# A change to a kernel

A Trainium2 kernel in raw Bass. Each change is traced through the code before it is run; then its result is given, and at the end why.

## The inputs

From the reference program:

~~~python
kernel_name = 'mk_seq_postln_d2_jaxref_r8_af3cf1'
~~~

The reference program's inputs, by name, type and shape:

~~~text
L0_attn_hidden_states: float32 [2, 1024, 128]
L0_attn_in_proj_w: float32 [512, 128]
L0_attn_conv_w: float32 [256, 4]
L0_attn_conv_b: float32 [256]
L0_attn_out_proj_w: float32 [128, 256]
L0_attn_log_dt: float32 [256]
L0_attn_A_re: float32 [256, 16]
L0_attn_A_im: float32 [256, 16]
L0_attn_C_re: float32 [256, 16]
L0_attn_C_im: float32 [256, 16]
L0_attn_D_skip: float32 [256]
L0_ffn_router_w: float32 [128, 64]
L0_ffn_router_b: float32 [64]
L0_ffn_w1: float32 [64, 128, 32]
L0_ffn_b1: float32 [64, 32]
L0_ffn_w2: float32 [64, 32, 128]
L0_ffn_b2: float32 [64, 128]
L0_ffn_sw1: float32 [2, 128, 256]
L0_ffn_sb1: float32 [2, 256]
L0_ffn_sw2: float32 [2, 256, 128]
L0_ffn_sb2: float32 [2, 128]
L1_attn_norm1_w: float32 [128]
L1_attn_norm2_w: float32 [128]
L1_attn_g_wq: float32 [128, 128]
L1_attn_g_kv_down: float32 [128, 32]
L1_attn_g_k_up: float32 [32, 32]
L1_attn_g_v_up: float32 [32, 32]
L1_attn_g_wo: float32 [128, 128]
L1_attn_l_wq: float32 [128, 128]
L1_attn_l_wk: float32 [128, 32]
L1_attn_l_wv: float32 [128, 32]
L1_attn_l_wo: float32 [128, 128]
L1_ffn_Wr: float32 [128, 8]
L1_ffn_br: float32 [8]
L1_ffn_W1: float32 [8, 128, 512]
L1_ffn_W2: float32 [8, 512, 128]
~~~

## The kernel

This version passes the check below. Parts that the changes do not touch are left out, as marked.

~~~python
import numpy as np
from contextlib import ExitStack
import concourse.bass as bass
from concourse import mybir
B, L, DM = 2, 1024, 128
T = B * L
CH = 512
NCH = T // CH
DIN, NST = 256, 16
MH = DIN // 128
Q = 32
NJ = L // Q
GC = 8
NG = MH * 32 // GC
E1, H1, ES, HS1 = 64, 32, 2, 256
KB1 = E1 * H1 // 128
KBS = ES * HS1 // 128
E2, FF2 = 8, 512
H, KVH, HD, LAT, WIN = 16, 4, 8, 32, 32
QL = 128 - WIN
NL = -(-L // QL)
LP = WIN + NL * QL
NQT = L // 128
NT = T // 128
AREA = 33000
EPS_LN, EPS_RMS = 1e-5, 1e-6
MAGIC = 12582912.0
TWO_PI = 6.283185
C1, C2 = 6.28125, 0.0019350051879882812
C3 = 2 * np.pi - C1 - C2
LOG_EXP = "natural_log_exp_and_others"
LOG2E, LN2H, LN2L = 1.4426950408889634, 0.693359375, -2.12194440e-4
K_Q31, K_MRE, K_MIM, K_LROW, K_JROW, K_SEL = 0, 1, 2, 3, 36, 68
K_MEAN, K_HEAD, K_DEN, K_ID, K_CAUS, K_BAND, K_N = 72, 200, 328, 456, 584, 712, 808
def constants():
# ... lines 36 to 44 left out
    c[:, K_MEAN:K_MEAN + 128] = 1.0 / 128
    c[:, K_HEAD:K_HEAD + 128] = (p[:, None] // HD == p[None] // HD) / HD
    c[:, K_DEN:K_DEN + 128] = p[:, None] == p[None] // 32 * 32 + HD
    c[:, K_ID:K_ID + 128] = np.eye(128)
    c[:, K_CAUS:K_CAUS + 128] = p[:, None] <= p[None]
# ... lines 50 to 52 left out
    for n, base in enumerate((1000000.0, 10000.0)):
        inv = 1.0 / np.float32(base) ** (np.arange(0, HD, 2, dtype=np.float32) / HD)
        ang = np.arange(L, dtype=np.float32)[:, None] * inv[None].astype(np.float32)
        cos, sin = np.cos(ang).T, np.sin(ang).T
        d = p % HD
        rope[n, 0] = cos[d // 2]
        rope[n, 1] = sin[d // 2] * np.where(d % 2 == 0, -1.0, 1.0)[:, None]
# ... lines 60 to 66 left out
    first = np.tile(np.arange(E2, 0, -1, dtype=np.float32), (128, NT))
# ... lines 68 to 72 left out
def lay_out(x):
# ... lines 74 to 104 left out
    for n in "gl":
        wq = x[f"L1_attn_{n}_wq"]
        a[f"{n}_q"] = np.concatenate([wq, wq[:, swap]], 1)
        wo = np.zeros((4, 32, 4, DM), np.float32)
        wo[:, :HD] = x[f"L1_attn_{n}_wo"].reshape(KVH, 4, HD, DM).transpose(0, 2, 1, 3)
        a[f"{n}_o"] = wo.reshape(128, -1)
    up, wk = x["L1_attn_g_k_up"], x["L1_attn_l_wk"]
# ... lines 112 to 115 left out
    a["r2_b"] = np.tile(x["L1_ffn_br"], (128, 1))
# ... lines 117 to 120 left out
def spread(ap, axis, n):
    dims = [list(d) for d in ap.ap]
    return bass.AP(tensor=ap.tensor, offset=ap.offset, ap=dims[:axis] + [[0, n]] + dims[axis:])
def build(nc, dram, out, stages=99):
    f32, f32r, bf16, i32 = (mybir.dt.float32, mybir.dt.float32r, mybir.dt.bfloat16, mybir.dt.int32)
    ALU, ACT, AX = mybir.AluOpType, mybir.ActivationFunctionType, mybir.AxisListType
    ADD, SUB, MUL = ALU.add, ALU.subtract, ALU.mult
    stack = ExitStack()
    def sem(name):
        return stack.enter_context(nc.semaphore(name))
    def sb(name, shape, dt=f32):
        return stack.enter_context(nc.sbuf_tensor(name, shape, dt))
    with stack:
        cst = sb("cst", [128, K_N])
        X = sb("X", [128, T])
# ... lines 136 to 138 left out
        wts = {name: sb("w_" + name, list(dram[name].shape)) for name in dram
               if name.split("_")[0] in ("r1", "m1", "norm", "g", "l", "r2", "sel2", "first")
               and name != "m1_w2"}
        two = [stack.enter_context(nc.psum_tensor(f"banks{i}", [128, 2, CH], f32)) for i in range(4)]
        bank = [two[i // 2][:, i % 2, :] for i in range(8)]
        eps = sb("eps", [128, 2])
        ssm_col = sb("ssm_col", [128, MH * 6])
        w_out = sb("w_out", [128, MH * 128])
        with nc.sbuf_tensor("arena", [128, AREA], f32) as arena:
            pass
        def place(at, *shape, dt=f32):
            n = int(np.prod(shape))
            words = n // (2 if dt == bf16 else 1)
            assert at + words <= AREA, (at, shape)
            v = arena[:, at:at + words]
            if dt != f32:
                v = v.bitcast(dt)
            names = "abcd"[:len(shape)]
            return v.rearrange(f"p ({' '.join(names)}) -> p {' '.join(names)}",
                               **{k: s for k, s in zip(names, shape)})
        def place_half(at, *shape):
            names = "abcd"[:len(shape)]
            n = int(np.prod(shape))
            assert at + n <= AREA and at % 8 == 0, (at, shape)
            with ExitStack() as here:
                if at:
                    here.enter_context(nc.sbuf_tensor(f"below_{len(halves)}", [128, at], f32))
                v = here.enter_context(nc.sbuf_tensor(f"half_{len(halves)}", [128, n], f32r))
                halves.append(v)
            return v[:, :].rearrange(f"p ({' '.join(names)}) -> p {' '.join(names)}",
                                     **{k: s for k, s in zip(names, shape)})
        halves = []
        def halve(eng, high, low, value, done):
            link(eng, eng.tensor_copy(high, value))
            eng.tensor_tensor(low, value, high.bitcast(f32), SUB).then_inc(done, 1)
        def product(pe, o, w, x, start, stop):
            (wh, wl), (xh, xl) = w, x
            pe.matmul(o, wh, xh, start=start, stop=False)
            pe.matmul(o, wh, xl, start=False, stop=False)
            return pe.matmul(o, wl, xh, start=False, stop=stop)
        def const(at, n, rows=128):
            return cst[0:rows, at:at + n]
        chain = {}
        def link(eng, ins):
            s = chain[eng.engine]
            s[1] += 1
            ins.then_inc(s[0], 1)
            eng.wait_ge(s[0], s[1])
# ... lines 187 to 197 left out
        def tok(c):
            return slice(c * CH, (c + 1) * CH)
        def xn_tok(c):
            return xn[:, c // 2, WIN + c % 2 * CH:WIN + (c % 2 + 1) * CH]
        def pe_norm(pe, k, rms):
            if not rms:
                for c in range(NCH):
                    pe.wait_ge(resid_ready, NCH * resid_index[k] + c + 1)
                    pe.matmul(bank[c][:, :], const(K_MEAN, 128), X[:, tok(c)], start=True, stop=True)\
                        .then_inc(mean_ready, 1)
            for c in range(NCH):
                pe.wait_ge(square_ready, NCH * k + c + 1)
                pe.matmul(bank[4 + c][:, :], const(K_MEAN, 128), sq[:, tok(c)], start=True, stop=True)\
                    .then_inc(var_ready, 1)
        def act_norm(act, k, rms):
# ... lines 213 to 223 left out
            for c in range(NCH):
                act.wait_ge(var_ready, NCH * k + c + 1)
                link(act, act.activation(y0[:, tok(c)], bank[4 + c][:, :], ACT.Ln,
                                         bias=eps[:, rms:rms + 1]))
                act.activation(y0[:, tok(c)], y0[:, tok(c)], ACT.Exp, scale=-0.5).then_inc(guess_ready, 1)
        def rsqrt_step(dve, guess, square, tmp, eps_value):
            link(dve, dve.scalar_tensor_tensor(tmp, guess, -0.5, guess, MUL, MUL))
            link(dve, dve.scalar_tensor_tensor(tmp, square, eps_value, tmp, ADD, MUL))
            link(dve, dve.scalar_tensor_tensor(guess, tmp, 1.5, guess, ADD, MUL))
# ... lines 233 to 258 left out
        EU = place(at, 64, 32); at += 2048
        EV = place(at, 64, 32); at += 2048
        F1 = place(at, 64, Q + 1); at += 64 * (Q + 1)
        F2 = place(at, 64, Q + 1); at += 64 * (Q + 1)
        TP = place(at, 64, Q); at += 2048
# ... lines 264 to 278 left out
        kd = nc.dram_tensor("taps", (4, 64, 64), f32, kind="Internal").ap()
# ... lines 280 to 317 left out
            def to_states(k):
                m, c0 = k // 4, GC * (k % 4)
                pe.wait_ge(xq_ready, m + 1)
                if k >= 2:
                    pe.wait_ge(uv_used, k - 1)
                for w, b0 in ((EU, 0), (EV, 2)):
                    for c in range(GC):
                        for g in range(4):
                            r = slice(32 * g, 32 * g + 32)
                            ins = pe.matmul(bank[b0 + k % 2][r, 64 * c:64 * c + 64], w[r, 32 * m + c0 + c, :],
                                            xq[r, m, :, c0 + c], start=True, stop=True)
                ins.then_inc(uv_ready, 1)
# ... lines 330 to 363 left out
        def lookup(act, n, dst, src, func, **kw):
            act.wait_ge(tables, n)
            act.activation(dst, src, func, **kw).then_inc(looked_up, 1)
        def act_ssm(act):
            for n in range(2 * MH * NCH):
                m, c = n // NCH, n % NCH
                act.wait_ge(xz_ready, n + 1)
                if m < MH:
                    d = xpad[:, m, c // 2, 3 + c % 2 * CH:3 + (c % 2 + 1) * CH]
                    if n == 0:
                        act.wait_ge(tables, 4)
                    act.activation(d, bank[n % 4][:, :], ACT.Copy).then_inc(xz_out, 1)
                else:
                    act.activation(sz[:, m - MH, tok(c)], bank[n % 4][:, :], ACT.Silu).then_inc(xz_out, 1)
# ... lines 378 to 399 left out
        def to_turns(dve, f, w, k):
            link(dve, dve.tensor_scalar(k, w, 1 / (2 * np.pi), MAGIC, MUL, ADD))
            link(dve, dve.tensor_scalar(k, k, MAGIC, None, SUB))
            for part in (C1, C2, C3):
                link(dve, dve.scalar_tensor_tensor(w, k, -part, w, MUL, ADD))
            return dve.tensor_scalar(f, w, 1 / (2 * np.pi), None, MUL)
        def wrap(dve, v, k):
            link(dve, dve.tensor_scalar(k, v, MAGIC, MAGIC, ADD, SUB))
            link(dve, dve.tensor_tensor(v, v, k, SUB))
# ... lines 409 to 449 left out
            def cmul(re, im, ar, ai, br, bi, conj):
                link(dve, dve.tensor_tensor(t1, ar, br, MUL))
                link(dve, dve.tensor_tensor(t2, ai, bi, MUL))
                link(dve, dve.tensor_tensor(re, t1, t2, ADD if conj else SUB))
                link(dve, dve.tensor_tensor(t1, ai, br, MUL))
                link(dve, dve.tensor_tensor(t2, ar, bi, MUL))
                link(dve, dve.tensor_tensor(im, t1, t2, SUB if conj else ADD))
# ... lines 457 to 502 left out
        def act_tables(act):
            a1, f1, v1 = (w[:, 0:1024].rearrange("p (c n) -> p c n", n=NST) for w in tmpw[:3])
            mag1, s1, h1 = (w[:, 1024:2048].rearrange("p (c n) -> p c n", n=NST) for w in tmpw[:3])
            lookup(act, 1, SN2, FR2, ACT.Sin, scale=TWO_PI)
            lookup(act, 1, SH2, FR2, ACT.Sin, scale=TWO_PI / 2)
            lookup(act, 3, s1, v1, ACT.Sin, scale=TWO_PI)
            lookup(act, 3, h1, v1, ACT.Sin, scale=TWO_PI / 2)
            lookup(act, 3, mag1, a1, ACT.Exp, scale=q31)
        def act_tables2(act):
            v2, m2, s2, h2 = (w.rearrange("p (c l) -> p c l", l=Q + 1) for w in tmpw)
            lookup(act, 6, m2, m2, ACT.Exp)
            lookup(act, 6, s2, v2, ACT.Sin, scale=TWO_PI)
            lookup(act, 6, h2, v2, ACT.Sin, scale=TWO_PI / 2)
            act.wait_ge(tables, 7)
            act.activation(cos_j, sin_j, ACT.Sin, scale=TWO_PI / 2).then_inc(looked_up, 1)
            act.wait_ge(looked_up, 9)
            act.activation(sin_j, sin_j, ACT.Sin, scale=TWO_PI).then_inc(looked_up, 1)
        def dve_ssm(dve):
            dve.wait_ge(taps_out, 16)
# ... lines 522 to 567 left out
        def act_ssm2(act):
            for n in range(MH * B):
                m, b = n // B, n % B
                act.wait_ge(conv_done, n + 1)
                o = u[:, m, L * b:L * b + L]
                act.activation(o, o, ACT.Silu, bias=ssm_col[:, 6 * m + 4:6 * m + 5]).then_inc(u_ready, 1)
            for k in range(NG):
                m, c0 = k // 4, GC * (k % 4)
                act.wait_ge(y_ready, k + 1)
                act.activation(ysb[:, m, :, c0:c0 + GC],
                               bank[4 + k % 2][:, :].rearrange("p (c t) -> p t c", c=GC), ACT.Copy).then_inc(y_copied, 1)
# ... lines 579 to 603 left out
        steps1 += [(c, kb) for c in (2, 3) for kb in shared + routed]
        before = [sum(kb < KB1 for c, kb in steps1[:n]) for n in range(len(steps1) + 1)]
        FIRST1 = 2 * KBS
        first_of = [steps1.index((c, KB1)) for c in range(NCH)]
# ... lines 608 to 617 left out
        def sp_moe1(sp):
            names = [n for n in wts]
            for n in names:
                sp.dma_start(wts[n][:, :], dram[n]).then_inc(m1_in, 16)
            sp.wait_ge(y_ready, NG)
            sp.dma_start(m1_w2, dram["m1_w2"].rearrange("p (a b) -> p a b", b=128)).then_inc(late_in, 16)
            sp.dma_start(sel1_f, dram["sel1"].rearrange("p (a b) -> p a b", b=128)).then_inc(late_in, 16)
        def pe_moe1(pe):
            pe.wait_ge(m1_in, 16 * len(wts))
            for t in range(NT):
                pe.wait_ge(normed, t // 4 + 1)
# ... lines 629 to 632 left out
            def turn(g):
                if g == 0:
                    pe.wait_ge(cw_ready, 1)
                if g >= 2:
                    pe.wait_ge(cwt_split, g - 1)
                for t in range(4 * g, 4 * g + 4):
                    ins = pe.transpose(bank[3 + g % 2][:, 128 * (t % 4):128 * (t % 4) + 128],
                                       cw2[:, t].rearrange("p a e -> p (a e)"), const(K_ID, 128))
                ins.then_inc(cwt_ready, 1)
# ... lines 642 to 662 left out
            def down(n):
                c, kb = steps1[n]
                if n == first_of[c] and c >= 2:
                    pe.wait_ge(resid_ready, NCH + c - 1)
                if n == 0:
# ... lines 668 to 675 left out
            for n in range(3):
                up(n)
            for n in range(len(steps1)):
                if n + 3 < len(steps1):
                    up(n + 3)
                down(n)
        def pool_moe1(pool):
            pool.wait_ge(m1_in, 16 * len(wts))
            pool.wait_ge(late_in, 32)
            w1 = m1_w1[:, :].rearrange("p (a b) -> p a b", b=128)
# ... lines 686 to 698 left out
        def low_half(eng, n):
            kb = steps1[n][1]
            if kb < KB1:
                eng.wait_ge(high_done, before[n] + 1)
            else:
                eng.wait_ge(silu_done, n + 1)
            if n >= 3:
                eng.wait_ge(down_done, n - 2)
            high, low = h_halves[n % 3]
            eng.tensor_tensor(low, (hidw if kb < KB1 else hid)[n % 3], high.bitcast(f32), SUB)\
                .then_inc(split_done, 1)
        def act_moe1(act):
            act.wait_ge(soft_in, 2)
            act.activation(logits, logits, ACT.Exp).then_inc(soft_out, 1)
            for n in range(len(steps1) + 1):
                if n < len(steps1):
                    c, kb = steps1[n]
                    act.wait_ge(up_ready, n + 1)
# ... lines 717 to 727 left out
                    ins.then_inc(silu_done, 1)
                if n >= 1 and steps1[n - 1][1] < KB1:
                    m = n - 1
                    act.wait_ge(scaled, before[m] + 1)
# ... lines 732 to 734 left out
        def dve_moe1(dve):
            dve.wait_ge(m1_in, 16 * len(wts))
            for h in range(2):
                dve.wait_ge(route_ready, h + 1)
# ... lines 739 to 765 left out
            def result(c):
                dve.wait_ge(m1_out, c + 1)
                dve.tensor_tensor(X[:, tok(c)], X[:, tok(c)], bank[6 + c % 2][:, :], ADD).then_inc(resid_ready, 1)
            N = len(steps1)
            for n in range(N + 5):
                if n < N and steps1[n][1] < KB1:
                    dve.wait_ge(silu_done, n + 1)
                    dve.wait_ge(spread_ready, before[n] + 1)
# ... lines 774 to 791 left out
        RING = 6
        probs = [work[:, 2 * CH * n:2 * CH * n + 2 * CH] for n in range(RING)]
        osb = [work[:, CH * n:CH * n + CH] for n in (12, 13)]
        onrm = [work[:, CH * n:CH * n + CH] for n in (14, 15)]
        rec, rec2 = [place(29440, CH), place(27136 + CH, CH)], place(27136, CH)
        q_dram = [nc.dram_tensor(f"q_parts{n}", (3, 128, T), bf16, kind="Internal").ap() for n in range(2)]
        k_dram = [nc.dram_tensor(f"k_parts{n}", (3, 32, T), bf16, kind="Internal").ap() for n in range(2)]
# ... lines 799 to 826 left out
            pool_core(pool)
        def pool_parts(pool, n):
            for i in range(NIT + 1):
                if i < NIT:
                    j = NIT * n + i
                    pool.wait_ge(high_ready, j + 1)
                    pool.tensor_tensor(rot[i], rot[i], parts[slot_of[j]][:, 0], SUB).then_inc(rest_ready, 1)
                if i >= 1:
                    j = NIT * n + i - 1
                    pool.wait_ge(mid_ready, j + 1)
                    pool.tensor_tensor(parts[slot_of[j]][:, 2], rot[i - 1], parts[slot_of[j]][:, 1], SUB)\
                        .then_inc(parts_ready, 1)
        scores_ready, exp_done, masked, pv_done, guessed = (
            sem(n) for n in ("scores_ready", "exp_done", "masked", "pv_done", "den_guessed"))
        masked_by_pool, den_read = sem("masked_by_pool"), sem("den_read")
        osb_ready, den_ready, on_ready, wo_ready, added = (
            sem(n) for n in ("osb_ready", "den_ready", "on_ready", "wo_ready", "added"))
        NIT = 1 + NCH
        sends = [KVH if i == 0 else 1 for i in range(NIT)] * 2
        slot_of = [j % 3 for j in range(2 * NIT)]
        def sent(j):
            return 16 * sum(sends[m] for m in range(j + 1) if slot_of[m] == slot_of[j])
        def item_banks(i):
            return [(4, 5), (2, 3), (0, 1), (2, 3), (0, 1)][i]
        def sp_attn(sp, n):
            if n == 0:
                sp.wait_ge(normed, 2 * NCH)
            else:
                sp.wait_ge(parts_ready, NIT)
            sp.dma_start(rope, dram["rope"][n]).then_inc(rope_in, 16)
            for i in range(NIT):
                j = NIT * n + i
                sp.wait_ge(parts_ready, j + 1)
                p = parts[slot_of[j]]
                if i == 0:
                    for c in range(NCH):
                        sp.dma_start(k_dram[n][:, :, tok(c)].rearrange("a r t -> r a t"), p[32 * c:32 * c + 32])\
                            .then_inc(parts_out[slot_of[j]], 16)
                else:
                    sp.dma_start(q_dram[n][:, :, tok(i - 1)].rearrange("a r t -> r a t"), p)\
                        .then_inc(parts_out[slot_of[j]], 16)
                if i in (2, 4):
                    b = i // 2 - 1
                    for m in range(NIT * n, j + 1):
                        sp.wait_ge(parts_out[slot_of[m]], sent(m))
                    sp.wait_ge(pads, b + 1)
                    if n == 1 and b == 0:
                        sp.wait_ge(pv_done, UG)
                    for a in range(3):
                        for c in range(3):
                            r = slice((3 * a + c) * HD, (3 * a + c) * HD + HD)
                            sp.dma_start(q9[b][r, :, 0:L], q_dram[n][c, :, L * b:L * b + L]
                                         .rearrange("(h d) t -> d h t", d=HD)).then_inc(in9[b], 16)
                            sp.dma_start(k9[b][r, :, WIN:WIN + L], k_dram[n][a, :, L * b:L * b + L]
                                         .rearrange("(h d) t -> d h t", d=HD)).then_inc(in9[b], 16)
        def v_tiles(n):
            return [(b, i) for b in range(B) for i in range(NL if n else NQT)]
        def pe_proj(pe, n):
            kv, q = (wts["g_kv"], wts["g_q"]) if n == 0 else (wts["l_kv"], wts["l_q"])
            for c in range(NCH):
                pe.wait_ge(normed, NCH * (2 + n) + c + 1)
                if n == 0:
                    if c >= 2:
                        pe.wait_ge(lat_copied, c - 1)
                    pe.matmul(bank[c % 2][0:LAT, :], wts["g_down"][:, :], xn_tok(c), start=True, stop=True)\
                        .then_inc(lat_ready, 1)
            if n == 0:
                pe.wait_ge(lat_copied, NCH)
            for t, (b, i) in enumerate(v_tiles(n)):
                l = lat[:, (NQT * b + i) * 128:(NQT * b + i) * 128 + 128] if n == 0 else xn[:, b, QL * i:QL * i + 128]
                ins = pe.matmul(bank[t // 16][:, 32 * (t % 16):32 * (t % 16) + 32], l, kv[:, 64:96],
                                start=True, stop=True)
            ins.then_inc(v_ready, 1)
            def project(i):
                j = NIT * n + i
                b0, b1 = item_banks(i)
                if i == 2:
                    pe.wait_ge(v_copied, n + 1)
                if i >= 3:
                    pe.wait_ge(rot_ready, j - 1)
                if i == 0:
                    for w, bk in ((0, b0), (32, b1)):
                        for c in range(NCH):
                            x = lat[:, tok(c)] if n == 0 else xn_tok(c)
                            ins = pe.matmul(bank[bk][32 * c:32 * c + 32, :], kv[:, w:w + 32], x, start=True, stop=True)
                else:
                    for w, bk in ((0, b0), (128, b1)):
                        ins = pe.matmul(bank[bk][:, :], q[:, w:w + 128], xn_tok(i - 1), start=True, stop=True)
                ins.then_inc(pr_ready, 1)
            def mean_square(i):
                j = NIT * n + i
                pe.wait_ge(rsq_ready, j + 1)
                if i >= 2:
                    pe.wait_ge(normed9, j - 1)
                pe.matmul(bank[6 + i % 2][:, :], const(K_HEAD, 128), rsq[i % 2], start=True, stop=True)\
                    .then_inc(ms_ready, 1)
            project(0)
            project(1)
            project(2)
            for i in range(NIT):
                mean_square(i)
                if i + 3 < NIT:
                    project(i + 3)
        def act_proj(act, n):
            if n == 0:
                for c in range(NCH):
                    act.wait_ge(lat_ready, c + 1)
                    act.activation(lat[:, tok(c)], bank[c % 2][0:LAT, :], ACT.Copy).then_inc(lat_copied, 1)
            def squares(i):
                j = NIT * n + i
                act.wait_ge(rot_ready, j + 1)
                if i >= 2:
                    act.wait_ge(ms_ready, j - 1)
                act.activation(rsq[i % 2], rot[i], ACT.Square).then_inc(rsq_ready, 1)
            def part(i, m):
                j = NIT * n + i
                act.wait_ge((normed9, rest_ready)[m], j + 1)
                if m == 0 and j >= 3:
                    act.wait_ge(parts_out[slot_of[j]], sent(j - 3))
                act.activation(parts[slot_of[j]][:, m], rot[i], ACT.Copy).then_inc((high_ready, mid_ready)[m], 1)
            squares(0)
            squares(1)
            for i in range(NIT + 2):
                if i < NIT:
                    j = NIT * n + i
                    act.wait_ge(ms_ready, j + 1)
                    if i >= 2:
                        act.wait_ge(normed9, j - 1)
                    link(act, act.activation(rgs[i % 2], bank[6 + i % 2][:, :], ACT.Ln, bias=eps[:, 1:2]))
                    act.activation(rgs[i % 2], rgs[i % 2], ACT.Exp, scale=-0.5).then_inc(gs_ready, 1)
                if i + 2 < NIT:
                    squares(i + 2)
                if 1 <= i <= NIT:
                    part(i - 1, 0)
                if i >= 2:
                    part(i - 2, 1)
        def dve_proj(dve, n):
            if n == 1:
                dve.wait_ge(pv_done, UG)
            link(dve, dve.memset(vt, 1.0))
            if n == 1:
                for b in range(B):
                    link(dve, dve.memset(vt[0:WIN, NL * b], 0.0))
            dve.wait_ge(v_ready, n + 1)
            nt = len(v_tiles(n))
            for t0 in range(0, nt, 16):
                m = min(16, nt - t0)
                ins = dve.tensor_copy(vt[:, t0:t0 + m, :, 0:HD], bank[t0 // 16][:, 0:32 * m]
                                      .rearrange("p (t k d) -> p t k d", k=KVH, d=HD))
            ins.then_inc(v_copied, 1)
            dve.wait_ge(rope_in, 16 * (n + 1))
            def rotate(i):
                j = NIT * n + i
                b0, b1 = item_banks(i)
                at = L if i == 0 else (i - 1) % 2 * CH
                dve.wait_ge(pr_ready, j + 1)
                if n:
                    dve.wait_ge(parts_ready, NIT)
                r = rot[i]
                link(dve, dve.tensor_tensor(r, bank[b0][:, :], rope[:, 0, at:at + CH], MUL))
                link(dve, dve.tensor_tensor(rot2, bank[b1][:, :], rope[:, 1, at:at + CH], MUL))
                dve.tensor_tensor(r, r, rot2, ADD).then_inc(rot_ready, 1)
            def finish(i):
                j = NIT * n + i
                r = rot[i]
                dve.wait_ge(gs_ready, j + 1)
                rsqrt_step(dve, rgs[i % 2], bank[6 + i % 2][:, :], rtm, EPS_RMS)
                dve.tensor_tensor(r, r, rgs[i % 2], MUL).then_inc(normed9, 1)
            rotate(0)
            rotate(1)
            for i in range(NIT):
                if i + 2 < NIT:
                    rotate(i + 2)
                finish(i)
        def tiles(n):
            if n == 0:
                return [(b, t, t + 1) for b in range(B) for t in range(NQT)]
            return [(b, t, 1) for b in range(B) for t in range(NL)]
        def units(n):
            return [(o, kt) for o, (b, t, nk) in enumerate(tiles(n)) for kt in range(nk)]
        UG, UL = len(units(0)), len(units(1))
        width = (128, QL)
        base_u, base_o = (0, UG), (0, len(tiles(0)))
        def ends(n):
            return {u: o for u, (o, kt) in enumerate(units(n)) if kt == tiles(n)[o][2] - 1}
        D_COPY, D_DEN, D_GUESS, D_NORM, D_OUT = 2, 3, 4, (3, 4), (6, 6)
        def wo_group(n, o):
            b, t, _ = tiles(n)[o]
            per = 4 if n == 0 else 5
            w = width[n]
            count = NQT if n == 0 else NL
            first = t // per * per
            full = t % per == per - 1 or t == count - 1
            g = sum(1 for m in range(o) if wo_full(n, m))
            return (t % per) * w, full, (L * b + first * w, min(L * b + (t + 1) * w, L * b + L)), g
        def wo_full(n, o):
            b, t, _ = tiles(n)[o]
            per = 4 if n == 0 else 5
            return t % per == per - 1 or t == (NQT if n == 0 else NL) - 1
        def pe_core(pe, n):
            U, E, TL, w = units(n), ends(n), tiles(n), width[n]
            wo = wts["g_o" if n == 0 else "l_o"]
            def scores(u, hp):
                o, kt = U[u]
                b, t, _ = TL[o]
                if hp == 0 and kt == 0 and t == 0:
                    pe.wait_ge(in9[b], 18 * 16 * (n + 1))
                if u == 0:
                    pe.wait_ge(parts_ready, NIT * (n + 1))
                else:
                    pe.wait_ge(exp_done, 2 * (base_u[n] + u) + hp - 1)
                k0 = WIN + 128 * kt if n == 0 else QL * t
                for kv in (2 * hp, 2 * hp + 1):
                    out_ = bank[kv][:, 0:4 * w].rearrange("p (h q) -> p h q", h=4)
                    ins = pe.matmul(out_, k9[b][:, kv, k0:k0 + 128],
                                    q9[b][:, 4 * kv:4 * kv + 4, w * t:w * t + w], start=True, stop=True)
                ins.then_inc(scores_ready, 1)
            def values(u):
                o, kt = U[u]
                b, t, nk = TL[o]
                if kt == nk - 1:
                    if n == 0:
                        pe.wait_ge(masked, 2 * (o + 1))
                    else:
                        pe.wait_ge(masked, 2 * base_o[n] + o + 1)
                        pe.wait_ge(masked_by_pool, o + 1)
                else:
                    pe.wait_ge(exp_done, 2 * (base_u[n] + u + 1))
                if kt == 0 and o >= 2:
                    pe.wait_ge(osb_ready, base_o[n] + o - 1)
                tile = (NQT if n == 0 else NL) * b + (kt if n == 0 else t)
                for kv in range(KVH):
                    p = probs[(2 * u + kv // 2) % RING]
                    ins = pe.matmul(bank[4 + o % 2][32 * kv:32 * kv + 32, 0:4 * w], vt[:, tile, kv, :],
                                    p[:, kv % 2 * CH:kv % 2 * CH + 4 * w], start=(kt == 0), stop=(kt == nk - 1))
                ins.then_inc(pv_done, 1)
            def denominators(o):
                pe.wait_ge(osb_ready, base_o[n] + o + 1)
                if o >= 1:
                    pe.wait_ge(den_read, base_o[n] + o)
                pe.matmul(bank[6][:, 0:4 * w], const(K_DEN, 128), osb[o % 2][:, 0:4 * w], start=True, stop=True)\
                    .then_inc(den_ready, 1)
            def outputs(o):
                at, full, cols, g = wo_group(n, o)
                pe.wait_ge(on_ready, base_o[n] + o + 1)
                if at == 0 and g >= 1:
                    if n == 0:
                        pe.wait_ge(resid_ready, NCH * 2 + g)
                    elif (g - 1) % 3 == 0:
                        pe.wait_ge(added, (g - 1) // 3 + 1)
                    else:
                        pe.wait_ge(resid_ready, NCH * 3 + (g - 1) // 3 * 2 + (g - 1) % 3)
                for h in range(4):
                    ins = pe.matmul(bank[7][:, at:at + w], wo[:, 128 * h:128 * h + 128],
                                    onrm[o % 2][:, w * h:w * h + w], start=(h == 0), stop=(h == 3))
                ins.then_inc(wo_ready, 1)
            scores(0, 0)
            scores(0, 1)
            for u in range(len(U) + D_OUT[n]):
                if u + 1 < len(U):
                    scores(u + 1, 0)
                if 1 <= u <= len(U):
                    values(u - 1)
                if u + 1 < len(U):
                    scores(u + 1, 1)
                if u - D_OUT[n] in E:
                    outputs(E[u - D_OUT[n]])
                if u - D_DEN in E:
                    denominators(E[u - D_DEN])
        def act_core(act, n):
            U, E, w = units(n), ends(n), width[n]
            for u in range(len(U) + D_GUESS):
                if n == 1 and u - D_GUESS in E:
                    o = E[u - D_GUESS]
                    r = rec[o % 2][:, 0:4 * w]
                    act.wait_ge(den_ready, base_o[n] + o + 1)
                    if o >= 2:
                        act.wait_ge(on_ready, base_o[n] + o - 1)
                    link(act, act.activation(r, bank[6][:, 0:4 * w], ACT.Ln))
                    act.activation(r, r, ACT.Exp, scale=-1.0).then_inc(guessed, 1)
                for hp in range(2 if u < len(U) else 0):
                    s = 2 * u + hp
                    act.wait_ge(scores_ready, 2 * base_u[n] + s + 1)
                    if s >= RING:
                        act.wait_ge(pv_done, base_u[n] + (s - RING) // 2 + 1)
                    p = probs[s % RING].rearrange("p (k c) -> p k c", k=2)[:, :, 0:4 * w]
                    act.activation(p, two[hp][:, :, 0:4 * w], ACT.Exp, scale=HD ** -0.5).then_inc(exp_done, 1)
                if u - D_COPY in E:
                    o = E[u - D_COPY]
                    act.wait_ge(pv_done, base_u[n] + u - D_COPY + 1)
                    if o >= 2:
                        act.wait_ge(on_ready, base_o[n] + o - 1)
                    act.activation(osb[o % 2][:, 0:4 * w], bank[4 + o % 2][:, 0:4 * w], ACT.Copy)\
                        .then_inc(osb_ready, 1)
        def core_mask(n):
            return spread(spread(const(K_CAUS, 128) if n == 0 else const(K_BAND, QL), 1, 4), 1, 2)
        def masked_part(s, w):
            return probs[s % RING].rearrange("p (k c) -> p k c", k=2)[:, :, 0:4 * w]\
                .rearrange("p k (h q) -> p k h q", h=4)
        def pool_core(pool):
            for u in range(UL):
                pool.wait_ge(exp_done, 2 * (UG + u) + 2)
                v = masked_part(2 * u + 1, width[1])
                pool.tensor_tensor(v, v, core_mask(1), MUL).then_inc(masked_by_pool, 1)
        def dve_core(dve, n):
            U, E, TL, w = units(n), ends(n), tiles(n), width[n]
            if n == 1:
                dve.wait_ge(parts_out[0], sent(max(j for j in range(2 * NIT) if slot_of[j] == 0)))
            mask, r2 = core_mask(n), rec2[:, 0:4 * w]
            def weigh(o, sign, r):
                if o >= 2:
                    dve.wait_ge(wo_ready, base_o[n] + o - 1)
                dve.scalar_tensor_tensor(onrm[o % 2][:, 0:4 * w], osb[o % 2][:, 0:4 * w], sign, r, MUL, MUL)\
                    .then_inc(on_ready, 1)
            for u in range(len(U) + D_OUT[n]):
                if n == 1 and u - D_NORM[n] in E:
                    o = E[u - D_NORM[n]]
                    r = rec[o % 2][:, 0:4 * w]
                    dve.wait_ge(guessed, o + 1)
                    if o >= 1:
                        dve.wait_ge(on_ready, base_o[n] + o)
                    dve.tensor_tensor(r2, bank[6][:, 0:4 * w], r, MUL).then_inc(den_read, 1)
                    dve.wait_ge(den_read, base_o[n] + o + 1)
                    link(dve, dve.scalar_tensor_tensor(r2, r2, 2.0, r, SUB, MUL))
                    weigh(o, -1.0, r2)
                if u < len(U) and u in E:
                    s = 2 * u
                    for hp in range(2 if n == 0 else 1):
                        dve.wait_ge(exp_done, 2 * base_u[n] + s + hp + 1)
                        v = masked_part(s + hp, w)
                        dve.tensor_tensor(v, v, mask, MUL).then_inc(masked, 1)
                if n == 0 and u - D_NORM[n] in E:
                    o = E[u - D_NORM[n]]
                    dve.wait_ge(den_ready, base_o[n] + o + 1)
                    if o >= 1:
                        dve.wait_ge(on_ready, base_o[n] + o)
                    dve.reciprocal(rec[0], bank[6][:, 0:4 * w]).then_inc(den_read, 1)
                    dve.wait_ge(den_read, base_o[n] + o + 1)
                    weigh(o, 1.0, rec[0])
                if u - D_OUT[n] in E:
                    o = E[u - D_OUT[n]]
                    at, full, (x0, x1), g = wo_group(n, o)
                    if full:
                        dve.wait_ge(wo_ready, base_o[n] + o + 1)
                        dve.wait_ge(x_kept if n == 0 else x_added, NCH)
                        ins = dve.tensor_tensor(X[:, x0:x1], X[:, x0:x1], bank[7][:, 0:x1 - x0], ADD)
                        ins.then_inc(resid_ready if n == 0 or g % 3 > 0 else added, 1)
        r2w, r2b, firstw, sel2f = wts["r2_w"], wts["r2_b"], wts["first"], wts["sel2"]
        m2_w1 = place(0, E2 * FF2)
        m2_w2 = place(E2 * FF2, E2 * 4, 128)
        D0 = 16896
        rt = place(D0, NT, E2)
        mk = place(D0 + 128, NT, E2)
        mk2 = place(D0 + 256, NT, 2 * E2)
        mrow = place(D0 + 512, 2, NT)
        mt = place(D0 + 1024, T)
        mtb = place(D0 + 3072, T, dt=bf16)
        selb = place(D0 + 4096, E2 + 1, 128, dt=bf16)
        pbx = place(D0 + 4864, T)
        ge = [work[:, 3 * T + CH * n:3 * T + CH * n + CH] for n in range(4)]
        up_halves = [place_half(D, E2 * FF2) for D in (2 * E2 * FF2, 0)]
        down_halves = [place_half(D, E2 * 4, 128) for D in (3 * E2 * FF2, E2 * FF2)]
        x2_halves = [[place_half(D0 + 6912 + CH * (2 * n + a), CH) for a in range(2)] for n in range(2)]
        xe = [[place_half(D0 + 8960 + CH * (2 * n + a), CH) for a in range(2)] for n in range(2)]
        g_halves = [[place_half(D0 + 11008 + CH * (2 * n + a), CH) for a in range(2)] for n in range(4)]
        w2_split, x2_split, gelu_split = (sem(n) for n in ("w_split_2", "x_split_2", "gelu_split"))
        route2_ready, sig_in, sig_out, mk_ready, mt_ready, mt_copied = (
            sem(n) for n in ("route2_ready", "sig_in", "sig_out", "mk_ready", "mt_ready", "mt_copied"))
        mb_ready, xe_ready, up2_ready, gelu_done, down2, m2_out, pb_ready, pb_copied = (
            sem(n) for n in ("mb_ready", "xe_ready", "up2_ready", "gelu_done", "down2", "m2_out", "pb_ready", "pb_copied"))
        KBE = FF2 // 128
        XFIRST = 5
        def sp_moe2(sp):
            sp.wait_ge(pv_done, UG + NL)
            sp.dma_start(m2_w1, dram["m2_w1"]).then_inc(m2_in, 16)
            sp.dma_start(m2_w2, dram["m2_w2"].rearrange("p (a b) -> p a b", b=128)).then_inc(m2_in, 16)
        def pe_moe2(pe):
            for t in range(NT):
                pe.wait_ge(normed, NCH * 4 + t // 4 + 1)
                ins = pe.matmul(bank[0][:, 8 * t:8 * t + 8], X[:, 128 * t:128 * t + 128], r2w[:, :],
                                start=True, stop=True)
            ins.then_inc(route2_ready, 1)
            pe.wait_ge(mk_ready, 1)
            for g in range(NCH):
                if g >= 2:
                    pe.wait_ge(mt_copied, g - 1)
                for t in range(4 * g, 4 * g + 4):
                    ins = pe.transpose(bank[1 + g % 2][0:16, 128 * (t % 4):128 * (t % 4) + 128], mk2[:, t], const(K_ID, 128))
                ins.then_inc(mt_ready, 1)
            pe.wait_ge(mt_copied, NCH)
            for c in range(NCH):
                if c >= 2:
                    pe.wait_ge(pb_copied, c - 1)
                pe.matmul(bank[1 + c % 2][:, :], sel2f[:, 128 * E2:128 * E2 + 128], mt[0:16, tok(c)],
                          start=True, stop=True).then_inc(pb_ready, 1)
            pe.wait_ge(pb_copied, NCH)
            pe.wait_ge(m2_in, 32)
            def masks(n):
                c, e = n // E2, n % E2
                if n >= 1:
                    pe.wait_ge(xe_ready, n)
                pe.matmul(bank[0][:, :], selb[0:16, e, :], mtb[0:16, tok(c)], start=True, stop=True)\
                    .then_inc(mb_ready, 1)
            def up(m):
                n, k = m // KBE, m % KBE
                e = n % E2
                pe.wait_ge(xe_ready, n + 1)
                if m >= 4:
                    pe.wait_ge(gelu_done, m - 3)
                pe.wait_ge(w2_split, 2 * e + 1)
                at = FF2 * e + 128 * k
                product(pe, bank[1 + m % 4][:, :], [w[:, at:at + 128] for w in up_halves], xe[n % 2],
                        True, True).then_inc(up2_ready, 1)
            def down(m):
                n, k = m // KBE, m % KBE
                c, e = n // E2, n % E2
                if e == 0 and k == 0 and c >= 2:
                    pe.wait_ge(resid_ready, NCH * 4 + c - 1)
                pe.wait_ge(gelu_split, m + 1)
                pe.wait_ge(w2_split, 2 * e + 2)
                product(pe, bank[6 + c % 2][:, :], [w[:, KBE * e + k, :] for w in down_halves], g_halves[m % 4],
                        e == 0 and k == 0, e == E2 - 1 and k == KBE - 1).then_inc(down2, 1)
            masks(0)
            masks(1)
            M = NCH * E2 * KBE
            for m in range(4):
                up(m)
            for m in range(M):
                if m + 4 < M:
                    up(m + 4)
                if m % KBE == 0 and m // KBE + 2 < NCH * E2:
                    masks(m // KBE + 2)
                down(m)
        def act_moe2(act):
            act.wait_ge(sig_in, 1)
            act.activation(rt, rt, ACT.Sigmoid).then_inc(sig_out, 1)
            for m in range(NCH * E2 * KBE):
                act.wait_ge(up2_ready, m + 1)
                if m >= 4:
                    act.wait_ge(down2, m - 3)
                act.activation(g_halves[m % 4][0], bank[1 + m % 4][:, :], ACT.Gelu)
                act.activation(ge[m % 4], bank[1 + m % 4][:, :], ACT.Gelu).then_inc(gelu_done, 1)
        def pool_moe2(pool):
            pool.wait_ge(m2_in, 32)
            pool.wait_ge(pv_done, UG + UL)
            def chunk(c):
                pool.wait_ge(normed, NCH * 4 + c + 1)
                if c >= 2:
                    pool.wait_ge(xe_ready, E2 * (c - 1))
                halve(pool, x2_halves[c % 2][0], x2_halves[c % 2][1], X[:, tok(c)], x2_split)
            for e in range(E2):
                w = slice(FF2 * e, FF2 * e + FF2)
                halve(pool, up_halves[0][:, w], up_halves[1][:, w], m2_w1[:, w], w2_split)
                w = slice(KBE * e, KBE * e + KBE)
                halve(pool, down_halves[0][:, w], down_halves[1][:, w], m2_w2[:, w], w2_split)
                if e >= XFIRST:
                    chunk(e - XFIRST)
            for c in range(E2 - XFIRST, NCH):
                chunk(c)
        def dve_moe2(dve):
            dve.wait_ge(route2_ready, 1)
            g = "p (t e) -> p t e"
            dve.tensor_tensor(rt, bank[0][:, 0:128].rearrange(g, e=E2), spread(r2b[:, :], 1, NT), ADD)\
                .then_inc(sig_in, 1)
            link(dve, dve.tensor_copy(selb[0:16], sel2f[:, :].rearrange("p (a b) -> p a b", b=128)))
            dve.wait_ge(sig_out, 1)
            link(dve, dve.tensor_reduce(mrow[:, 0], rt, AX.X, ALU.max))
            link(dve, dve.tensor_tensor(mk, rt, spread(mrow[:, 0], 2, E2), ALU.is_equal))
            link(dve, dve.tensor_tensor(mk, mk, firstw[:, :].rearrange(g, e=E2), MUL))
            link(dve, dve.tensor_reduce(mrow[:, 1], mk, AX.X, ALU.max))
            link(dve, dve.tensor_tensor(mk2[:, :, 0:E2], mk, spread(mrow[:, 1], 2, E2), ALU.is_equal))
            dve.tensor_tensor(mk2[:, :, E2:], mk2[:, :, 0:E2], spread(mrow[:, 0], 2, E2), MUL).then_inc(mk_ready, 1)
            for c in range(NCH):
                dve.wait_ge(mt_ready, c + 1)
                link(dve, dve.tensor_copy(mt[0:16, tok(c)], bank[1 + c % 2][0:16, :]))
                dve.tensor_copy(mtb[0:16, tok(c)], mt[0:16, tok(c)]).then_inc(mt_copied, 1)
            for c in range(NCH):
                dve.wait_ge(pb_ready, c + 1)
                dve.tensor_copy(pbx[:, tok(c)], bank[1 + c % 2][:, :]).then_inc(pb_copied, 1)
            def result(c):
                dve.wait_ge(m2_out_at(c)[0], m2_out_at(c)[1])
                t = pbx[:, tok(c)]
                link(dve, dve.tensor_tensor(t, t, bank[6 + c % 2][:, :], MUL))
                dve.tensor_tensor(X[:, tok(c)], X[:, tok(c)], t, ADD).then_inc(resid_ready, 1)
            def masked_tokens(n):
                c = n // E2
                dve.wait_ge(mb_ready, n + 1)
                dve.wait_ge(x2_split, c + 1)
                if n >= 2:
                    dve.wait_ge(up2_ready, KBE * (n - 1))
                for a in range(2):
                    ins = dve.tensor_tensor(xe[n % 2][a], x2_halves[c % 2][a].bitcast(f32), bank[0][:, :], MUL)
                ins.then_inc(xe_ready, 1)
            masked_tokens(0)
            masked_tokens(1)
            for m in range(NCH * E2 * KBE):
                dve.wait_ge(gelu_done, m + 1)
                if m >= 4:
                    dve.wait_ge(down2, m - 3)
                high, low = g_halves[m % 4]
                dve.tensor_tensor(low, ge[m % 4], high.bitcast(f32), SUB).then_inc(gelu_split, 1)
                n = m // KBE + 2
                if m % KBE == 1 and n < NCH * E2:
                    masked_tokens(n)
                if m % (KBE * E2) == KBE * 2 and m > KBE * E2:
                    result(m // (KBE * E2) - 1)
            result(NCH - 1)
        def m2_out_at(c):
            return down2, KBE * E2 * (c + 1)
        block = stack.enter_context(nc.Block())
        @block.sync
        def _(sp):
            sp_ssm(sp)
            n_norms = 1
            if stages >= 2:
                sp_moe1(sp)
# ... lines 1343 to 1356 left out
        def _(pool):
            if stages >= 2:
                pool_moe1(pool)
            if stages >= 3:
                pool_attn(pool)
            if stages >= 4:
                pool_moe2(pool)
# ... lines 1364 to 1415 left out
def kernel(**inputs):
    from concourse import bacc
    from concourse.bass_utils import run_bass_kernel_spmd
    nc = bacc.Bacc("TRN2", target_bir_lowering=False, num_devices=1)
    arrays = {"in_" + k: v for k, v in lay_out({k: np.asarray(v) for k, v in inputs.items()}).items()}
    dram = {k[3:]: nc.dram_tensor(k, v.shape, mybir.dt.from_np(v.dtype), kind="ExternalInput").ap()
            for k, v in arrays.items()}
    out = nc.dram_tensor("out", (DM, T), mybir.dt.float32, kind="ExternalOutput").ap()
    build(nc, dram, out)
    r = run_bass_kernel_spmd(nc, [arrays], core_ids=[0])
    return np.ascontiguousarray(np.asarray(r.results[0]["out"]).T).reshape(B, L, DM)
~~~

## The check

Each version is built for the chip and then run in the instruction-level simulator with its race detector on. The run must end, and the outputs must be finite and agree with the reference within bounds. A version can fail by a data race, a semaphore race, a deadlock, NaN or inf, wrong values, a read of memory that it has not written, or a refusal by the build. The simulator fills memory that was never written with NaN and refuses most reads of bytes that still belong to an earlier tile. The race detector takes semaphore waits and drains, with what follows from them, as order. Queue order serves between TensorE's matmuls and transposes, except in the row-tile case below; on another engine it does not order a compute instruction's write after an earlier compute instruction's read, whatever the distance. It also counts as data races, when nothing orders them, two engines on one PSUM bank and 32-partition quadrant, reads included; two matmuls from different row tiles of one tiling mode into one bank and quadrant; and two Pool instructions in which different Q7 cores both read or both write the same 16 partitions, the cores being counted from each operand's start partition. A wait on an engine's compute instruction covers its earlier compute instructions. Most reads of SBUF or PSUM bytes last written under another tensor's name are refused, padding included.

## Change 1, to the kernel above

~~~diff
--- before.py
+++ after.py
@@ -1009,7 +1009,8 @@
         base_u, base_o = (0, UG), (0, len(tiles(0)))
         def ends(n):
             return {u: o for u, (o, kt) in enumerate(units(n)) if kt == tiles(n)[o][2] - 1}
-        D_COPY, D_DEN, D_GUESS, D_NORM, D_OUT = 2, 3, 4, (3, 4), (6, 6)
+        D_VALUES, D_COPY, D_DEN, D_NORM, D_OUT = (1, 2), (2, 3), (3, 4), (3, 5), (6, 7)
+        D_GUESS = 5
         def wo_group(n, o):
             b, t, _ = tiles(n)[o]
             per = 4 if n == 0 else 5
@@ -1085,17 +1086,24 @@
             for u in range(len(U) + D_OUT[n]):
                 if u + 1 < len(U):
                     scores(u + 1, 0)
-                if 1 <= u <= len(U):
-                    values(u - 1)
+                if D_VALUES[n] <= u < len(U) + D_VALUES[n]:
+                    values(u - D_VALUES[n])
                 if u + 1 < len(U):
                     scores(u + 1, 1)
                 if u - D_OUT[n] in E:
                     outputs(E[u - D_OUT[n]])
-                if u - D_DEN in E:
-                    denominators(E[u - D_DEN])
+                if u - D_DEN[n] in E:
+                    denominators(E[u - D_DEN[n]])
         def act_core(act, n):
             U, E, w = units(n), ends(n), width[n]
             for u in range(len(U) + D_GUESS):
+                for hp in range(2 if u < len(U) else 0):
+                    s = 2 * u + hp
+                    act.wait_ge(scores_ready, 2 * base_u[n] + s + 1)
+                    if s >= RING:
+                        act.wait_ge(pv_done, base_u[n] + (s - RING) // 2 + 1)
+                    p = probs[s % RING].rearrange("p (k c) -> p k c", k=2)[:, :, 0:4 * w]
+                    act.activation(p, two[hp][:, :, 0:4 * w], ACT.Exp, scale=HD ** -0.5).then_inc(exp_done, 1)
                 if n == 1 and u - D_GUESS in E:
                     o = E[u - D_GUESS]
                     r = rec[o % 2][:, 0:4 * w]
@@ -1104,16 +1112,9 @@
                         act.wait_ge(on_ready, base_o[n] + o - 1)
                     link(act, act.activation(r, bank[6][:, 0:4 * w], ACT.Ln))
                     act.activation(r, r, ACT.Exp, scale=-1.0).then_inc(guessed, 1)
-                for hp in range(2 if u < len(U) else 0):
-                    s = 2 * u + hp
-                    act.wait_ge(scores_ready, 2 * base_u[n] + s + 1)
-                    if s >= RING:
-                        act.wait_ge(pv_done, base_u[n] + (s - RING) // 2 + 1)
-                    p = probs[s % RING].rearrange("p (k c) -> p k c", k=2)[:, :, 0:4 * w]
-                    act.activation(p, two[hp][:, :, 0:4 * w], ACT.Exp, scale=HD ** -0.5).then_inc(exp_done, 1)
-                if u - D_COPY in E:
-                    o = E[u - D_COPY]
-                    act.wait_ge(pv_done, base_u[n] + u - D_COPY + 1)
+                if u - D_COPY[n] in E:
+                    o = E[u - D_COPY[n]]
+                    act.wait_ge(pv_done, base_u[n] + u - D_COPY[n] + 1)
                     if o >= 2:
                         act.wait_ge(on_ready, base_o[n] + o - 1)
                     act.activation(osb[o % 2][:, 0:4 * w], bank[4 + o % 2][:, 0:4 * w], ACT.Copy)\
@@ -1139,6 +1140,12 @@
                 dve.scalar_tensor_tensor(onrm[o % 2][:, 0:4 * w], osb[o % 2][:, 0:4 * w], sign, r, MUL, MUL)\
                     .then_inc(on_ready, 1)
             for u in range(len(U) + D_OUT[n]):
+                if u < len(U) and u in E:
+                    s = 2 * u
+                    for hp in range(2 if n == 0 else 1):
+                        dve.wait_ge(exp_done, 2 * base_u[n] + s + hp + 1)
+                        v = masked_part(s + hp, w)
+                        dve.tensor_tensor(v, v, mask, MUL).then_inc(masked, 1)
                 if n == 1 and u - D_NORM[n] in E:
                     o = E[u - D_NORM[n]]
                     r = rec[o % 2][:, 0:4 * w]
@@ -1149,12 +1156,6 @@
                     dve.wait_ge(den_read, base_o[n] + o + 1)
                     link(dve, dve.scalar_tensor_tensor(r2, r2, 2.0, r, SUB, MUL))
                     weigh(o, -1.0, r2)
-                if u < len(U) and u in E:
-                    s = 2 * u
-                    for hp in range(2 if n == 0 else 1):
-                        dve.wait_ge(exp_done, 2 * base_u[n] + s + hp + 1)
-                        v = masked_part(s + hp, w)
-                        dve.tensor_tensor(v, v, mask, MUL).then_inc(masked, 1)
                 if n == 0 and u - D_NORM[n] in E:
                     o = E[u - D_NORM[n]]
                     dve.wait_ge(den_ready, base_o[n] + o + 1)
~~~

### Trace

1. The diff, hunk by hunk.
 - Constants: `D_VALUES` is new, (1, 2). `D_COPY` goes from 2 to (2, 3), `D_DEN` from 3 to (3, 4), `D_NORM` from (3, 4) to (3, 5), `D_OUT` from (6, 6) to (6, 7), and `D_GUESS` from 4 to 5.
 - `pe_core`: `values` and `denominators` take per-layer lags. Touched: banks 4 to 6, `pv_done`, `den_ready`.
 - `act_core`: the Exp of the scores goes before the guess. The copy takes `D_COPY[n]`. Touched: `probs`, `rec`, `osb`, and `exp_done`, `guessed`, `osb_ready`.
 - `dve_core`: the mask goes before the n = 1 normalisation. Touched: `probs`, `rec2`, `onrm`, and `masked`, `den_read`, `on_ready`.
 - No wait is removed; each moves with its instruction. No shape or address changes.

2. Numbers. QL = 96 and NL = 11, so UL = 22 with one unit per tile; in n = 1, u equals o. UG = 2·(1+…+8) = 72, and `base_o` = (0, 16).

3. Does n = 0 change? The lags are 1, 2, 3, 3, 6, as before. The guess is absent, and Exp still precedes the copy. The mask still precedes the n = 0 reciprocal, because only the n = 1 block stood before it. The Act loop gains one trip; its test `u - D_COPY[n] in E` finds nothing at len(U)+4. The n = 0 streams are identical.

4. n = 1, order per iteration u.
 - PE: scores(u+1,0), values(u-2), scores(u+1,1), outputs(u-7), denominators(u-4).
 - Act: exp(u,0), exp(u,1), guess(u-5), copy(u-3).
 - DVE: mask(u), norm(u-5), then the residual add for u-7 where a group is full.
 - Pool: mask of the second half of u.

5. Do three ring units suffice with values one unit later? RING = 6 holds three units. exp(u,·) has s = 2u or 2u+1 and waits for `pv_done` at `base_u[n] + (s - RING) // 2 + 1` = 72 + u - 2, which means values(0..u-3). PE issues values(u-3) in iteration u-1. First case: exp(3,0) waits for 73. PE iteration 2 issues scores(3,0), then values(0), which needs `masked` 33 and `masked_by_pool` 1. Both come from exp(0), so the wait is met. exp(4,0) waits for 74, from values(1) in PE iteration 3. For memory, slot 2u % 6 is rewritten only after values(u-3) read it, and that read waited for both masks. No overwrite is early.

6. Can scores stall on Exp? scores(u+1,0) waits for `exp_done` 2(72+u)+1, which is exp(u,0). Act reaches it after copy(u-4) in iteration u-1. scores(u+1,1) waits for exp(u,1), which needs scores(u,1) from PE iteration u-1. Banks 0/1 and 2/3 are thus read out before reuse.

7. Middle trip u = 10, checked for a cycle.
 - PE scores(11,0): needs exp(10,0); that needs scores(10,0) and values(7), both in PE iteration 9. It also waits for `in9[1]`, whose DMAs hang on projections and pads, not on this loop as far as printed.
 - PE values(8): needs mask(8) on both engines, and `osb_ready` 16+7, copies 0 to 6. copy(6) is in Act iteration 9.
 - PE outputs(3): needs `on_ready` 16+4, weigh(3), in DVE iteration 8. Tile 3 has at = 288, so there is no bank-reuse wait.
 - PE denominators(6): needs copy(6), and `den_read` 16+6, the read of tile 5. That is DVE iteration 10.
 - DVE iteration 10: mask(10) needs exp(10,0); norm(5) needs `guessed` 6.
 - Act iteration 10: guess(5) needs `den_ready` 16+6, denominators(5), PE iteration 9, and `on_ready` 16+4. It comes before copy(7), which needs `on_ready` 16+6, weigh(5).
 - weigh(5) needs `wo_ready` 16+4, outputs(3), issued by PE iteration 10 before its denominators.
 Each need points to an earlier iteration or an earlier place in the same one. The chain is guess(5), read of bank 6, outputs(3), weigh(5), copy(7): no cycle.

8. What when outputs starts a new group? Tile 5 (g = 1, at = 0) is PE iteration 12 and waits for `added` 1. Tile 4's residual add is in DVE iteration 11, after outputs(4) in PE iteration 11. Tile 10 waits for `resid_ready` 13, from tile 9. Tile 11 (g = 3) waits for 14, from tile 10. With `D_OUT` equal on both engines, the add of tile u-8 always lies one iteration back. Its DVE iteration u-1 otherwise needs exp(u-1,0), guess(u-6) and outputs(u-8), all already reachable. The wait for `x_added` has its producer left out; its place on its queue is not altered.

9. The tail. PE runs u = 0 to 28. values(21) is at 23, inside `u < len(U) + D_VALUES[n]` = 24; denominators(21) is at 25 and outputs(21) at 28. Act runs to 26: copy(21) at 24, guess(21) at 26. DVE runs to 28: norm(21) at 26 and the add at 28. No tile is dropped.

10. Does a delayed operation lose its buffer? `osb` has two slots. copy(o) waits for weigh(o-2), which followed denominators(o-2) through `den_ready` and `guessed`. Bank 4+o%2: values(o) waits for copy(o-2). `rec[o % 2]`: guess(o) waits for weigh(o-2), its last reader. `rec2`: norm(o) waits for `on_ready` of o-1. `onrm`: weigh(o) waits for outputs(o-2). All waits count tiles, not iterations, so the larger lags cannot outrun them.

11. PSUM bank sharing. The Trainium skill's PSUM page says two engines on one bank and quadrant collide, reads included. Bank 6: Act's Ln is linked before its Exp, the Exp raises `guessed`, DVE reads after that, and PE rewrites it only after `den_read`. Bank 7: a new group waits for the residual add. Banks 4 and 5 alternate between values and copy under `pv_done` and `osb_ready`.

12. First use of `rec[1]` and `rec2` over earlier arena data. Could the guess now run before DVE's `parts_out[0]` wait? guess(1) needs `den_ready` 18, denominators(1), which needs `den_read` 17, issued by DVE after that wait. guess(0) moves later in Act's stream, after exp(4) and exp(5), so it keeps its earlier order.

13. Later users of the arena. `sp_moe2` starts at `pv_done` UG+NL, after values(10). PE has by then issued denominators(7) and outputs(4), exactly as when values lagged by 1 and denominators by 3. Only scores run further ahead, into units 11 and 12, which belong to batch 1. Exp may reach unit 12 at that point; it writes only `probs`. The position of `work` and `q9` is left out, but the DMA's wait covered unit 10 and no more before, with scores and Exp of later units free to run in either version. Pool's wait for UG+UL likewise leaves the same final copies and weighs open.

14. Could moving the DVE mask break a same-engine order? mask(u) touches the first-half slot of unit u; norm(u-5) touches `rec`, `rec2`, `osb` and `onrm`. These are separate bytes: ring words end at 12·CH and `osb` starts there. Its earlier access to the slot, mask(u-3), is ordered through `masked`, values(u-3), `pv_done` and exp(u). Semaphores keep one incrementing engine each in the printed parts.

15. Weighing. The riskiest access is exp(u) writing a ring slot while values lags two units. `act.wait_ge(pv_done, base_u[n] + (s - RING) // 2 + 1)` closes it, and the placing of values(u-3) in PE iteration u-1 lets the wait end. The tight cycle around guess, weigh and copy also opens. No fault was found in the printed lines, so the forecast is a pass, with the left-out producers as the remaining doubt.

Verdict before the run: it passes the check (chance of passing: 94 in 100).

### Result

The version passed the check.

## Why change 1 passed

A near version deadlocked:

~~~text
DeadlockException: Deadlock detected!
simulate(): machine quiescent with 24 timeline(s) still parked — deadlock:
  core 0 I-238: parked on SemWait { wait: SyncWait { sync_type: semaphore, id: 184, ant_name: Some("pv_done"), wait_mode: sem_ge_imm, wait_value: Some(83), wait_reg: None }, receive_overhead_ns: 0 }
  core 0 I-4148: parked on SemWait { wait: SyncWait { sync_type: semaphore, id: 182, ant_name: Some("exp_done"), wait_mode: sem_ge_imm, wait_value: Some(161), wait_reg: None }, receive_overhead_ns: 29 }
[cut]
~~~

From that version to this one:

~~~diff
--- before.py
+++ after.py
@@ -1010,5 +1010,5 @@
         def ends(n):
             return {u: o for u, (o, kt) in enumerate(units(n)) if kt == tiles(n)[o][2] - 1}
-        D_VALUES, D_COPY, D_DEN, D_NORM, D_OUT = (1, 2), (2, 3), (3, 4), (3, 5), (6, 8)
+        D_VALUES, D_COPY, D_DEN, D_NORM, D_OUT = (1, 2), (2, 3), (3, 4), (3, 5), (6, 7)
         D_GUESS = 5
         def wo_group(n, o):
~~~

A tight place is how late `outputs` may come in layer n = 1. In Act's trip o+3, `copy(o)` waits for `weigh(o-2)`, which waits for `outputs(o-4)` through `dve.wait_ge(wo_ready, base_o[n] + o - 1)`. `D_OUT[1] = 7` puts that call in PE trip o+3. The two score groups before it need Exp of unit o+3, which Act issues before `copy(o)`.

With 8, `outputs(o-4)` falls in PE trip o+4, behind `scores(o+5, 0)`. That needs Exp of unit o+4, which Act issues after `copy(o)`. The cycle first closes at o = 4: `copy(4)` in Act trip 7 needs `weigh(2)`, that needs `outputs(0)` in PE trip 8, and `scores(9, 0)` stands before it. Its wait is 2·(72+9)-1 = 161, the value printed for `exp_done`; Exp through unit 7 gives 160.

By the code, I-4148 is likely that PE wait: DVE's mask of unit 8 also asks for 161, but DVE would still be in `weigh(2)`. `pv_done` 83 fits `sp.wait_ge(pv_done, UG + NL)`, a bystander.

The rule comes from the code: each engine's wait holds back its later instructions, so the waits must not form a cycle. The message shows the stop but does not name the cycle.

On a chip. No chip run of this version is shown, and a pass in the simulator leaves that open.

The trace in hindsight. The forecast was right. Step 7 decided it: it puts `outputs(3)`, `weigh(5)` and `copy(7)` in trip 10, with `scores(11,0)` needing exp(10,0). It does not state that Exp of unit 10 precedes `copy(7)` on Act, the link whose slack is used up; step 4 lists that order. Step 15 named the ring slot as the riskiest access, while the near version failed in the output lag.

Step 13 is false in "Only scores run further ahead, into units 11 and 12": in PE trip 12 `scores(13, 0)` stands before `values(10)`. It also rested on the unprinted position of `work` and `q9`; step 8 rested on the unprinted producer of `x_added`. The pass settles both for the simulator. Step 10 is false where it calls `weigh(o-2)` the last reader of `rec[o % 2]`: in n = 1 `weigh` reads `rec2`, and the last reader is the linked `scalar_tensor_tensor` before it. The wait on `on_ready` still covers that reader.

To carry over. When lags in a loop pipelined over several engines change, take the last consumer that frees a buffer and check that the waits issued before it on its own engine do not need work that another engine issues after waiting for that buffer.
